# First-expert activation staging in the routing and experts block: PSUM reads by the scalar and vector engines, the raw SBUF copies, and their semaphores

A Trainium2 kernel in raw Bass, reviewed for correctness before it was run.

## The reference

~~~python
import numpy as np
import jax
import jax.numpy as jnp
def _softmax(x, axis=-1):
    return jax.nn.softmax(x, axis=axis)
def _gelu(x):
    return jax.nn.gelu(x, approximate=True)
def _silu(x):
    return jax.nn.silu(x)
def _sigmoid(x):
    return jax.nn.sigmoid(x)
def _layernorm(x, axis=-1, eps=1e-05):
    m = jnp.mean(x, axis=axis, keepdims=True)
    v = jnp.var(x, axis=axis, keepdims=True)
    return (x - m) / jnp.sqrt(v + eps)
def _scatter_add(tgt, idx, src, axis=0):
    return tgt.at[idx].add(src)
def _segment_sum(src, seg, n):
    return jax.ops.segment_sum(src, seg, n)
kernel_name = 'mk_adaln_ffn_d1_seqx_r2_9d275b'
def setup_inputs(seed: int=0):
    np.random.seed(seed)
    _w = jnp.asarray
    def _rec_inputs():
        import jax
        import jax.numpy as jnp
        _rk = jax.random.key(seed)
        x = -0.0002928 + 1 * jax.random.normal(jax.random.fold_in(_rk, 1), (16, 512, 512), jnp.float32)
        _lenS = 512 - jax.random.randint(jax.random.fold_in(_rk, 7), (16,), 0, max(1, 512 // 4) + 1, jnp.int32)
        _lenS2 = 512 - jax.random.randint(jax.random.fold_in(_rk, 8), (16,), 0, max(1, 512 // 4) + 1, jnp.int32)
        fside_16xSxS_0 = -5.72187e-05 + 0.999849 * jax.random.normal(jax.random.fold_in(_rk, 11), (16, 512, 512), jnp.float32)
        cond_64 = -0.0265395 + 0.99382 * jax.random.normal(jax.random.fold_in(_rk, 13), (16, 64), jnp.float32)
        _validS = jnp.arange(512)[None, :] < _lenS[:, None]
        _validS2 = jnp.arange(512)[None, :] < _lenS2[:, None]
        _causal = jnp.tril(jnp.ones((512, 512), dtype=bool))
        mask_BxS_bk0 = jnp.logical_not(jnp.broadcast_to(_validS[:, :], (16, 512)))
        return (x, fside_16xSxS_0, cond_64, mask_BxS_bk0)
    x, fside_16xSxS_0, cond_64, mask_BxS_bk0 = _rec_inputs()
    def _L0_cond_setup():
        import jax, jax.numpy as jnp
        import numpy as np
        B, N, DIM, H, DH = (2, 1024, 512, 16, 64)
        INNER = H * DH
        EPS = 1e-05
        def layernorm(x, g):
            mean = jnp.mean(x, axis=-1, keepdims=True)
            var = jnp.var(x, axis=-1, keepdims=True)
            return (x - mean) * jax.lax.rsqrt(var + EPS) * g
        key = jax.random.key(seed)
        ks = jax.random.split(key, 10)
        x = jax.random.normal(ks[0], (B, N, DIM), dtype=jnp.float32)
        attn_bias = jax.random.normal(ks[1], (H, N, N), dtype=jnp.float32)
        mask = jax.random.randint(ks[2], (B, N), 0, 2).astype(bool)
        g_in = jnp.ones((DIM,), dtype=jnp.float32)
        null_attn_bias = jax.random.normal(ks[3], (H,), dtype=jnp.float32)
        null_kv = jax.random.normal(ks[4], (2, DH), dtype=jnp.float32)
        Wq = jax.random.normal(ks[5], (DIM, INNER), dtype=jnp.float32) * 0.02
        Wkv = jax.random.normal(ks[6], (DIM, 2 * DH), dtype=jnp.float32) * 0.02
        Wo = jax.random.normal(ks[7], (INNER, DIM), dtype=jnp.float32) * 0.02
        g_out = jnp.ones((DIM,), dtype=jnp.float32)
        return {'x': x, 'attn_bias': attn_bias, 'mask': mask, 'g_in': g_in, 'null_attn_bias': null_attn_bias, 'null_kv': null_kv, 'Wq': Wq, 'Wkv': Wkv, 'Wo': Wo, 'g_out': g_out}
    _L0_cond_all = _L0_cond_setup()
    _L0_cond_in = {k: v for k, v in _L0_cond_all.items() if k in ('g_in', 'null_attn_bias', 'Wq', 'Wkv', 'Wo', 'g_out')}
    del _L0_cond_all
    def _L0_ffn_setup():
        import jax, jax.numpy as jnp
        import numpy as np
        import math
        B, L, D = (4, 2048, 512)
        F = 2048
        E = 16
        CAP_FACTOR = 1.0
        EPS = 1e-05
        key = jax.random.key(seed)
        ks = jax.random.split(key, 8)
        std = 0.02
        return {'x': jax.random.normal(ks[0], (B, L, D), dtype=jnp.float32), 'norm_weight': jnp.ones((D,), dtype=jnp.float32), 'router_weight': jax.random.normal(ks[1], (E, D), dtype=jnp.float32) * std, 'router_bias': jnp.zeros((E,), dtype=jnp.float32), 'fc1_weight': jax.random.normal(ks[2], (E, F, D), dtype=jnp.float32) * std, 'fc1_bias': jnp.zeros((E, F), dtype=jnp.float32), 'fc2_weight': jax.random.normal(ks[3], (E, D, F), dtype=jnp.float32) * std, 'fc2_bias': jnp.zeros((E, D), dtype=jnp.float32)}
    _L0_ffn_all = _L0_ffn_setup()
    _L0_ffn_in = {k: v for k, v in _L0_ffn_all.items() if k in ('norm_weight', 'router_weight', 'router_bias', 'fc1_weight', 'fc1_bias', 'fc2_weight', 'fc2_bias')}
    del _L0_ffn_all
    return {'x': x, 'fside_16xSxS_0': fside_16xSxS_0, 'cond_64': cond_64, 'mask_BxS_bk0': mask_BxS_bk0, 'L0_cond_g_in': _L0_cond_in['g_in'], 'L0_cond_null_attn_bias': _L0_cond_in['null_attn_bias'], 'L0_cond_Wq': _L0_cond_in['Wq'], 'L0_cond_Wkv': _L0_cond_in['Wkv'], 'L0_cond_Wo': _L0_cond_in['Wo'], 'L0_cond_g_out': _L0_cond_in['g_out'], 'L0_ffn_norm_weight': _L0_ffn_in['norm_weight'], 'L0_ffn_router_weight': _L0_ffn_in['router_weight'], 'L0_ffn_router_bias': _L0_ffn_in['router_bias'], 'L0_ffn_fc1_weight': _L0_ffn_in['fc1_weight'], 'L0_ffn_fc1_bias': _L0_ffn_in['fc1_bias'], 'L0_ffn_fc2_weight': _L0_ffn_in['fc2_weight'], 'L0_ffn_fc2_bias': _L0_ffn_in['fc2_bias']}
def reference(x, fside_16xSxS_0, cond_64, mask_BxS_bk0, L0_cond_g_in, L0_cond_null_attn_bias, L0_cond_Wq, L0_cond_Wkv, L0_cond_Wo, L0_cond_g_out, L0_ffn_norm_weight, L0_ffn_router_weight, L0_ffn_router_bias, L0_ffn_fc1_weight, L0_ffn_fc1_bias, L0_ffn_fc2_weight, L0_ffn_fc2_bias):
    import jax
    import jax.numpy as jnp
    def _L0_cond_ref(x, attn_bias, mask, g_in, null_attn_bias, null_kv, Wq, Wkv, Wo, g_out):
        import jax, jax.numpy as jnp
        import numpy as np
        B, N, DIM, H, DH = (2, 1024, 512, 16, 64)
        INNER = H * DH
        EPS = 1e-05
        def layernorm(x, g):
            mean = jnp.mean(x, axis=-1, keepdims=True)
            var = jnp.var(x, axis=-1, keepdims=True)
            return (x - mean) * jax.lax.rsqrt(var + EPS) * g
        b, n, _ = x.shape
        scale = DH ** (-0.5)
        xn = layernorm(x, g_in)
        q = (xn @ Wq).reshape(b, n, H, DH).transpose(0, 2, 1, 3) * scale
        kv = xn @ Wkv
        k, v = (kv[..., :DH], kv[..., DH:])
        nk = jnp.broadcast_to(null_kv[0], (b, 1, DH))
        nv = jnp.broadcast_to(null_kv[1], (b, 1, DH))
        k = jnp.concatenate([nk, k], axis=1)
        v = jnp.concatenate([nv, v], axis=1)
        sim = jnp.einsum('bhid,bjd->bhij', q, k)
        null_col = jnp.broadcast_to(null_attn_bias[:, None, None], (H, n, 1))
        bias = jnp.concatenate([null_col, attn_bias], axis=-1)
        sim = sim + bias
        neg = -jnp.finfo(sim.dtype).max
        j = n + 1
        causal_mask = jnp.triu(jnp.ones((n, j), dtype=bool), k=j - n + 1)
        sim = jnp.where(causal_mask, neg, sim)
        mask_p = jnp.pad(mask, ((0, 0), (1, 0)), constant_values=True)
        sim = jnp.where(mask_p[:, None, None, :], sim, neg)
        attn = jax.nn.softmax(sim, axis=-1)
        out = jnp.einsum('bhij,bjd->bhid', attn, v)
        out = out.transpose(0, 2, 1, 3).reshape(b, n, INNER)
        out = out @ Wo
        return layernorm(out, g_out)
    def _L0_ffn_ref(x, norm_weight, router_weight, router_bias, fc1_weight, fc1_bias, fc2_weight, fc2_bias):
        import jax, jax.numpy as jnp
        import numpy as np
        import math
        B, L, D = (4, 2048, 512)
        F = 2048
        E = 16
        CAP_FACTOR = 1.0
        EPS = 1e-05
        b, l, d = x.shape
        n_tokens = b * l
        n_experts = router_weight.shape[0]
        capacity = max(1, math.ceil(CAP_FACTOR * n_tokens / n_experts))
        top_k = min(capacity, n_tokens)
        xf = x.reshape(n_tokens, d)
        rms = jnp.sqrt(jnp.mean(xf * xf, axis=-1, keepdims=True) + EPS)
        xn = xf / rms * norm_weight
        logits = xn @ router_weight.T + router_bias
        probs = jax.nn.softmax(logits, axis=-1)
        _, idx = jax.lax.top_k(logits.T, top_k)
        xe = xn[idx]
        h = jnp.einsum('ecd,efd->ecf', xe, fc1_weight) + fc1_bias[:, None, :]
        h = jax.nn.gelu(h, approximate=False)
        y = jnp.einsum('ecf,edf->ecd', h, fc2_weight) + fc2_bias[:, None, :]
        gates = jnp.take_along_axis(probs.T, idx, axis=1)
        flat_idx = idx.reshape(-1)
        contrib = (y * gates[:, :, None]).reshape(-1, d)
        output = jnp.zeros((n_tokens, d), dtype=x.dtype).at[flat_idx].add(contrib)
        gate_sums = jnp.zeros((n_tokens, 1), dtype=x.dtype).at[flat_idx].add(gates.reshape(-1, 1))
        assigned = gate_sums > 0
        output = jnp.where(assigned, output / jnp.where(assigned, gate_sums, 1.0), output)
        return output.reshape(b, l, d)
    x = x + _L0_ffn_ref(_L0_cond_ref(x, fside_16xSxS_0, mask_BxS_bk0, L0_cond_g_in, L0_cond_null_attn_bias, cond_64, L0_cond_Wq, L0_cond_Wkv, L0_cond_Wo, L0_cond_g_out), L0_ffn_norm_weight, L0_ffn_router_weight, L0_ffn_router_bias, L0_ffn_fc1_weight, L0_ffn_fc1_bias, L0_ffn_fc2_weight, L0_ffn_fc2_bias)
    return x
_drawn_inputs = setup_inputs
def setup_inputs(seed=0):
    import zlib
    import numpy as np
    out = dict(_drawn_inputs(seed))
    spreads = {'L0_cond_g_in': (1.0, 0.6),
     'L0_cond_g_out': (1.0, 0.54),
     'L0_ffn_norm_weight': (1.0, 0.6),
     'L0_ffn_router_bias': (0.0, 0.8),
     'L0_ffn_fc1_bias': (0.0, 0.677),
     'L0_ffn_fc2_bias': (0.0, 0.363)}
    factors = {}
    for name, (base, spread) in spreads.items():
        noise = np.random.default_rng([zlib.crc32(name.encode()), seed]).standard_normal(out[name].shape)
        drawn = base * np.exp(spread * noise) if base else spread * noise
        out[name] = jnp.asarray(drawn.astype(out[name].dtype))
    for name, factor in factors.items():
        out[name] = (out[name] * factor).astype(out[name].dtype)
    return out
~~~

## The kernel before

This version failed with a data race:

~~~text
PsumBankConflict: PSUM bank conflict (core 0): DVE READ(experts_b_y0) and the earlier Activation READ(experts_b_y0) both use PSUM bank 3, partitions 0-31, and nothing orders them: the earlier instruction is Activation instruction #719 and engine DVE is only synchronized with Activation instructions through #717. Two engines may not access one 2048-byte PSUM bank within the same 32-partition quadrant at the same time, reads included and whether or not their bytes overlap (here partitions 0-127 on Activation and 0-127 on DVE): the bank is one single-ported RAM per partition and the hardware does not arbitrate. On trn2 the NEFF runs to completion and NRT reports TRAINIUM_NC_ERROR_TYPE_PSUM_COLLISION (NRT_EXEC_COMPLETED_WITH_ERR, code 1004), a colliding read can return corrupted data and a colliding Activation or DVE write is mostly dropped; measured for every pairing of a PE write, an Activation read or write and a DVE read or write in one block, clean across quadrants and across banks. Order the two with a semaphore wait, or put them on different banks. (neuron-cc's scheduler fences such pairs, in a pass concourse does not run; Tile serializes the accesses to each PSUM bank.)
Prior Instruction I-8009 : ACT Activation out=[dt.float32@experts_x_raw_set+512:[[2048, 128], [1, 512]]] in=[dt.float32@experts_b_y0_set:[[512, 128], [1, 512]], 0, 1, 0] func=ActivationFunctionType.Copy  update:S[experts_x_raw_ready]+=2
[cut]
~~~

Parts that the change does not touch are left out, as marked.

~~~python
from contextlib import ExitStack
import concourse.bass as bass
import concourse.mybir as mybir
from concourse.alu_op_type import AluOpType as ALU
F32 = mybir.dt.float32
F32R = mybir.dt.float32r
BF16 = mybir.dt.bfloat16
I32 = mybir.dt.int32
U32 = mybir.dt.uint32
U8 = mybir.dt.uint8
I16 = mybir.dt.int16
U16 = mybir.dt.uint16
ACT = mybir.ActivationFunctionType
AX_X = mybir.AxisListType.X
P = 128
B, S, D = 16, 512, 512
H, DH = 16, 64
E, F = 16, 2048
N = B * S
NT = N // P
QT = S // P
KD = D // P
KO = H * DH // P
CAP = N // E
CT = CAP // P
FT = F // P
GH = 4
NG = H // GH
SCALE = DH ** -0.5
EPS = 1e-5
MASKED = -1e30
NONE = NT
KCOLS = 8
DEPTH = 7
NPAIR = 256
EP = E + 2
CLEARED = 54
ATTEND_SIGNALS = {
# ... lines 39 to 69 left out
def make_lists(nc, ctx, io, keep):
    with ExitStack() as scope:
        def sb(name, shape, dt=F32):
            return scope.enter_context(nc.sbuf_tensor("lists_" + name, shape, dt))
        def sem(name):
            return ctx.enter_context(nc.semaphore("lists_" + name))
# ... lines 76 to 91 left out
        diag = sb("diag", [P, NT * QT])
        begin = sb("begin", [P, NT])
        hit_k = sb("hit_k", [P, 2, NT * QT])
        junk = sb("junk", [P, NT * QT])
# ... lines 96 to 104 left out
        with nc.Block() as block:
# ... lines 106 to 161 left out
            def _(dve):
# ... lines 163 to 184 left out
                ranks = rank_k[:, :].rearrange("p (t k) -> p t k", k=QT)
                step.step(nc.vector.tensor_reduce(begin[:, :], seen_pair[:, :, :], AX_X, ALU.add))
                step.step(nc.vector.tensor_tensor(begin[:, :], ranks[:, :, QT - 1], begin[:, :], ALU.subtract))
                step.step(nc.vector.tensor_tensor(carry[:, :].rearrange("p (t k) -> p t k", k=QT), ranks,
                                                  spread(begin[:, :], [P, NT, QT]), ALU.subtract))
                step.inc(nc.vector.tensor_scalar(carry[:, :], carry[:, :], 1.0, None, ALU.is_gt))
                dve.wait_ge(iotas_done, 4)
# ... lines 192 to 223 left out
def attend(nc, ctx, io, keep):
    with ExitStack() as scope:
        def sb(name, shape, dt=F32):
            return scope.enter_context(nc.sbuf_tensor("attend_" + name, shape, dt))
# ... lines 228 to 268 left out
        bank = [scope.enter_context(nc.psum_tensor(f"attend_bank{n}", [P, 512], F32)) for n in range(8)]
# ... lines 270 to 309 left out
        CONSTANTS = 9
# ... lines 311 to 1068 left out
def route_and_experts(nc, ctx, io, keep):
    HALF = CAP // 2
    Q = FT // 2
    G = E * Q
    A11, A12, A22, S1, S2, S3, S4 = range(7)
    B11, B22, B21, T1, T3, T2, T4 = range(7)
    RAW_B12, RAW_B11, RAW_B22, RAW_B21 = range(4)
    J = NT // (P // E)
    L = P // E
    W = J * P
    HW = W // 2
    ROUNDS = 16
    HALVES = ROUNDS // 2
    CUT = 384
    UNIT = 2.0 ** -16
    LA, LB = 32, CAP // 32
    WHOLE = 1.5 * 2 ** 23
    SOURCE, WEIGHT, TOKEN = range(3)
    with ExitStack() as scope:
        scope.enter_context(nc.allow_low_precision(reason="counts are whole numbers up to 1024"))
        def sb(name, shape, dt=F32):
            return scope.enter_context(nc.sbuf_tensor("experts_" + name, shape, dt))
        def sem(name):
            return ctx.enter_context(nc.semaphore("experts_" + name))
        def bank(name):
            return scope.enter_context(nc.psum_tensor("experts_" + name, [P, 512], F32))
# ... lines 1095 to 1108 left out
        x_lo = sb("x_lo", [P, 2, 7, 2, HALF], F32R)
        x_raw = sb("x_raw", [P, 4, 2, HALF])
        b1 = sb("b1_sb", [P, E, FT])
        b1_now = sb("b1_now", [P, FT])
# ... lines 1113 to 1138 left out
        halves = [t[:, :, :].rearrange("p a b -> p (a b)")[:, n * W:(n + 1) * W] for t in (rows, y) for n in range(2)]
        halves += [x_raw[:, :, :, :].rearrange("p a k t -> p (a k t)")[:, n * W:(n + 1) * W] for n in range(2)]
        lg, val, zero, rank_e, mirror, key = halves
        rank_g, low, greater, rest, equal = lg, val, val, mirror, key
# ... lines 1143 to 1156 left out
        limit = [sb("limit_hi", [P, 4]), sb("limit_lo", [P, 4])]
        next_limit = sb("next_limit", [P, 4])
        met = sb("met", [P, 4])
        steps = sb("steps", [P, 1])
        base = sb("base", [P, 1])
        found = [sb("found_hi", [P, 1]), sb("found_lo", [P, 1])]
        share = sb("share", [P, 1])
        same_r, same_h, ident_r = [h_lo[:, 0, 0, n * P:(n + 1) * P] for n in range(3)]
        same_i, same, before = p1_copy[:, 0:P].bitcast(I32), p1_copy[:, P:2 * P], p5_copy[:, 0:P]
        tile_id = sb("tile_id", [P, NT])
        source = sb("source", [P, NT])
        b_val, b_pos = b_y[0:2], b_y[2:4]
        b_met, b_gt, b_eq = b_a, b_b, b_c
        b_b11, b_b21, b_b12, b_b22 = b_y
        hot_b = zero.bitcast(BF16)[:, 0:NT * LB].rearrange("p (t b) -> p t b", b=LB)
        lg_ready = sem("lg_ready")
        val_turned, val_ready, key_ready, low_ready = sem("val_turned"), sem("val_ready"), sem("key_ready"), sem("low_ready")
        iota_ready, same_int, same_ready, before_ready = (
            sem("iota_ready"), sem("same_int"), sem("same_ready"), sem("before_ready"))
        counted_d, counted_a, summed = sem("counted_d"), sem("counted_a"), sem("summed")
        limit_ready, next_limit_ready, met_ready = sem("limit_ready"), sem("next_limit_ready"), sem("met_ready")
        shifted, exp_ready = sem("shifted"), sem("exp_ready")
        gt_ranked, eq_ranked, gt_summed, eq_summed = (
            sem("gt_ranked"), sem("eq_ranked"), sem("gt_summed"), sem("eq_summed"))
        flag_ready, pos_turned, pos_read, meta_ready, meta_out = (
            sem("flag_ready"), sem("pos_turned"), sem("pos_read"), sem("meta_ready"), sem("meta_out"))
        r_step, r_soft = sem("r_step"), sem("r_soft")
        first_hot, first_from, first_part = sem("first_hot"), sem("first_from"), sem("first_part")
        first_hi, first_lo, weight_step = sem("first_hi"), sem("first_lo"), sem("weight_step")
        first_rows = [sem(f"first_rows{c}") for c in range(CT)]
        by_row = keep["logits"][:, 0:NT, :].rearrange("p (l j) e -> p j l e", j=J)
        lg_by_row = lg.rearrange("p (j l e) -> p j l e", l=L, e=E)
        high = key.bitcast(I16).rearrange("p (w two) -> p w two", two=2)[:, :, 1]
        low_bits = key.bitcast(U16).rearrange("p (w two) -> p w two", two=2)[:, :, 0]
        def searched(n):
            return high if n < HALVES else rest
        def step_of(n):
            return 4.0 ** (HALVES - 1 - n) if n < HALVES else UNIT * 4.0 ** (ROUNDS - 1 - n)
        def limits(n):
            return limit[0] if n < HALVES else limit[1]
        w1_in = [sem(f"w1_in{slot}") for slot in range(2)]
        w2_in = [sem(f"w2_in{slot}") for slot in range(2)]
        b1_in, b1_ready, b2_in = sem("b1_in"), sem("b1_ready"), sem("b2_in")
        s_done, w1_hi_done, w1_lo_done = sem("s_done"), sem("w1_hi_done"), sem("w1_lo_done")
        w2_hi_done, w2_lo_done = sem("w2_hi_done"), sem("w2_lo_done")
        product_done, copy_done, sum_done = sem("product_done"), sem("copy_done"), sem("sum_done")
        gelu_done, h_hi_done, h_lo_done = sem("gelu_done"), sem("h_hi_done"), sem("h_lo_done")
        fc2_done, y_ready, y_based, y_scaled, y_added = (
            sem("fc2_done"), sem("y_ready"), sem("y_based"), sem("y_scaled"), sem("y_added"))
        hot_step, hot_ready, list_summed, name_ready, list_ready, list_moved = (
            sem("hot_step"), sem("hot_ready"), sem("list_summed"), sem("name_ready"), sem("list_ready"),
            sem("list_moved"))
        meta_in, rows_in, rows_id_ready, next_ready = sem("meta_in"), sem("rows_in"), sem("rows_id_ready"), sem("next_ready")
        ids_ready, weight_ready = sem("ids_ready"), sem("weight_ready")
        x_turned, x_raw_ready, t_ready = sem("x_turned"), sem("x_raw_ready"), sem("t_ready")
        x_hi_ready, x_lo_ready = sem("x_hi_ready"), sem("x_lo_ready")
        passed, x_copied = sem("passed"), sem("x_copied")
        def side_of(tensor, side, blocks):
            return tensor[:, bass.ds(side, 1), blocks, :, :].rearrange("p o b k t -> p (o b k t)")
        with nc.Block() as block:
            @block.sync
            def _(sp):
# ... lines 1219 to 1237 left out
                sp.wait_ge(meta_ready, 2)
                sp.wait_ge(x_turned, KD)
                for n in range(L):
                    sp.dma_start(keep["meta_dram"].rearrange("(p t) c -> p t c", t=NT)[:, n * J:(n + 1) * J, :],
# ... lines 1242 to 1266 left out
            def _(pool):
# ... lines 1268 to 1296 left out
                def fetch_rows(n):
# ... lines 1298 to 1300 left out
                    if not first:
                        pool.wait_ge(x_turned, n * KD)
                        alone(pool, passed)
                    for c in range(CT):
# ... lines 1305 to 1367 left out
                            move_list(e + 2)
                        elif q == 8:
                            fetch_meta(e + 2)
                    add_rows(e)
                    weight_sums(e * (Q // 2) + (Q + 4) // 2, e * Q + (Q + 4), 0)
                    pool.wait_ge(y_added, (e + 1) * CT * 16)
                    adopt(e + 1)
                for q in range(3, Q - 2):
                    weight_sums((E - 1) * (Q // 2) + (q + 2) // 2, (E - 1) * Q + q + 2, q % 2)
                add_rows(E - 1)
                pool.wait_ge(y_added, E * CT * 16)
                pool.wait_ge(meta_in, (E + 1) * CT * 16)
            @block.scalar
            def _(act):
                def split_w1_raw(turn, slot):
                    act.wait_ge(w1_in[slot], (turn + 1) * 16)
                    nc.scalar.activation(w1_hi[:, slot, 0:3, :], w1_raw[:, slot, 1:4, :], ACT.Copy).then_inc(w1_hi_done, 1)
                def split_w1_sums(g, slot):
                    act.wait_ge(s_done, (g + 1) * 4)
                    nc.scalar.activation(w1_hi[:, slot, 3:7, :], s_raw[:, slot, :, :], ACT.Copy)\
                        .then_inc(w1_hi_done, 1)
                def x_copy(n, k, source):
                    first = RAW_B12 if k < 2 else RAW_B22
                    act.wait_ge(x_turned, n * KD + k + 1)
                    nc.scalar.activation(x_raw[:, first:first + 2, k % 2, :],
                                         source[:, :].rearrange("p (b t) -> p b t", t=HALF), ACT.Copy)\
                        .then_inc(x_raw_ready, 1)
                def split_x_raw(n, side):
                    act.wait_ge(x_raw_ready, (n + 1) * KD)
                    alone(act, passed)
                    nc.scalar.activation(side_of(x_hi, side, slice(B11, T1)),
                                         x_raw[:, RAW_B11:, :, :].rearrange("p b k t -> p (b k t)"), ACT.Copy)\
                        .then_inc(x_hi_ready, 1)
                def split_x_sums(n, side):
                    act.wait_ge(t_ready, (n + 1) * 8)
                    alone(act, passed)
                    nc.scalar.activation(side_of(x_hi, side, slice(T1, T4 + 1)),
                                         y[:, :, :].rearrange("p b n -> p (b n)"), ACT.Copy).then_inc(x_hi_ready, 1)
                def scale_row(n, c):
                    act.wait_ge(weight_ready, n + 1)
                    act.wait_ge(y_based, CT + n * CT + c + 1)
                    nc.scalar.activation(y[:, c, :], y[:, c, :], ACT.Copy, scale=weight[:, c:c + 1]).then_inc(y_scaled, 1)
                def adopt_b1(e):
                    nc.scalar.activation(b1_now[:, :], b1[:, bass.ds(e, 1), :].rearrange("p o f -> p (o f)"), ACT.Copy)\
                        .then_inc(b1_ready, 1)
                def first_split(out, source):
                    nc.scalar.activation(side_of(x_hi, 0, slice(out, out + 1)), source, ACT.Copy).then_inc(first_hi, 1)
                def first_sum_split(out, ready):
                    act.wait_ge(t_ready, ready)
                    first_split(out, y[:, out - T1, :])
                def first_raw(out, source):
                    nc.scalar.activation(x_raw[:, out, :, :].rearrange("p k t -> p (k t)"), source, ACT.Copy)\
                        .then_inc(x_raw_ready, 2)
                def period(e, q, g, turn, ahead=True, begin=(), middle=(), end=()):
                    slot = q % 2
                    act.wait_ge(product_done, g * 7 + 1)
                    nc.scalar.activation(p1_copy[:, :], b_a[:, 0:HALF], ACT.Copy).then_inc(copy_done, 1)
                    for extra in begin:
                        extra()
                    act.wait_ge(product_done, 3 if isinstance(g, int) and g == 0 else g * 7 + 2)
                    nc.scalar.activation(p5_copy[:, :], b_b[:, 0:HALF], ACT.Copy).then_inc(copy_done, 1)
                    if ahead:
                        split_w1_raw(turn + (1 if q % 2 else 0), 1 - slot)
                        split_w1_sums(g + 1, 1 - slot)
                    act.wait_ge(product_done, g * 7 + 4)
                    nc.scalar.activation(u2_copy[:, :], b_a[:, 0:HALF], ACT.Copy).then_inc(copy_done, 1)
                    for extra in middle:
                        extra()
                    act.wait_ge(w2_in[slot], (turn + 1) * 16)
                    if not (isinstance(g, int) and g == 0):
                        act.wait_ge(fc2_done, g)
                    nc.scalar.activation(w2_hi[:, slot, :], w2_raw[:, slot, :], ACT.Copy).then_inc(w2_hi_done, 1)
                    if q == 0:
                        act.wait_ge(b1_ready, e + 1)
                    act.wait_ge(sum_done, g * 3 + 2)
                    nc.scalar.activation(h[:, 0, :], h[:, 0, :], ACT.Gelu,
                                         bias=b1_now[:, 2 * q:2 * q + 1]).then_inc(gelu_done, 1)
                    act.wait_ge(gelu_done, g * 3 + 1)
                    nc.scalar.activation(h_hi[:, slot, 0, :], h[:, 0, :], ACT.Copy).then_inc(h_hi_done, 1)
                    act.wait_ge(sum_done, g * 3 + 3)
                    nc.scalar.activation(h[:, 1, HALF:CAP], h[:, 1, HALF:CAP], ACT.Gelu,
# ... lines 1449 to 1455 left out
                        extra()
                for a in range(2):
                    act.wait_ge(val_turned, a + 1)
                    nc.scalar.activation(val[:, a * HW:(a + 1) * HW], b_val[a][:, :], ACT.Copy).then_inc(val_ready, 1)
                act.wait_ge(key_ready, 2)
                for n in range(ROUNDS):
                    act.wait_ge(limit_ready, n + 1)
                    for k, cols, out in ((1, slice(0, W), slice(0, W)), (3, slice(CUT, W), slice(W, 2 * W - CUT))):
                        nc.scalar.activation(reached_a[:, out], searched(n)[:, cols], ACT.Sign, bias=limits(n)[:, k:k + 1],
                                             scale=-1.0, accum_out=count_a[:, k:k + 1]).then_inc(counted_a, 1)
                    if n == 1:
                        nc.scalar.activation(low, low_bits, ACT.Copy, scale=UNIT).then_inc(low_ready, 1)
                    elif n == 6:
                        act.wait_ge(shifted, 4)
                        nc.scalar.activation(gate[:, :, :], gate[:, :, :], ACT.Exp).then_inc(exp_ready, 1)
                    elif n == 8:
                        split_w1_raw(0, 0)
                    elif n == 9:
                        split_w1_sums(0, 0)
                for a in range(2):
                    half = slice(a * NT // 2, (a + 1) * NT // 2)
                    act.wait_ge(first_hot, a + 1)
                    nc.scalar.activation(named[:, half, 2, :], hot_b[:, half, :], ACT.Copy, scale=part_id[:, 0:1])\
                        .then_inc(first_part, 1)
                act.wait_ge(b1_in, 16)
                nc.scalar.activation(warm[:, :], b1[:, 0, 0:1], ACT.Gelu).then_inc(passed, 1)
                adopt_b1(0)
                act.wait_ge(x_turned, 1)
                first_split(B11, b_b11[:, :])
                act.wait_ge(x_turned, 2)
                first_split(B21, b_b21[:, :])
                first_raw(RAW_B11, b_b11[:, :])
                act.wait_ge(x_turned, 3)
                first_raw(RAW_B12, b_b12[:, :])
                first_sum_split(T1, 2)
                first_sum_split(T2, 4)
                def first_b22():
                    act.wait_ge(x_turned, 4)
                    first_split(B22, b_b22[:, :])
                period(0, 0, 0, 0, begin=(first_b22, lambda: first_sum_split(T3, 6), lambda: first_sum_split(T4, 8)))
                with act.Fori(0, E - 1) as e:
                    side = act.snap((e + 1) % 2)
                    for q in range(1, Q):
                        middle, end = (), ()
                        if q == 4:
                            middle = (lambda: x_copy(e + 1, 0, b_c),)
                            end = (lambda: x_copy(e + 1, 1, b_turn),)
                        elif q == 5:
                            middle = (lambda: x_copy(e + 1, 2, b_c),)
                            end = (lambda: x_copy(e + 1, 3, b_turn),)
                        elif q == 6:
                            middle = (lambda: split_x_raw(e + 1, side),)
                            end = (lambda: split_x_sums(e + 1, side),)
                        elif q == Q - 1:
                            end = (lambda: adopt_b1(e + 1),)
                        period(e, q, e * Q + q, e * (Q // 2) + q // 2, middle=middle, end=end)
                    period(e + 1, 0, e * Q + Q, e * (Q // 2) + Q // 2,
                           end=tuple(lambda c=c: scale_row(e, c) for c in range(CT)))
                for q in range(1, Q):
                    g = (E - 1) * Q + q
                    period(E - 1, q, g, g // 2, ahead=q < Q - 1)
                for c in range(CT):
                    scale_row(E - 1, c)
            @block.vector
            def _(dve):
                def split_w1(g, slot, part):
                    dve.wait_ge(w1_hi_done, g * 2 + part + 1)
                    of, source = ((slice(0, 3), w1_raw[:, slot, 1:4, :]), (slice(3, 7), s_raw[:, slot, :, :]))[part]
# ... lines 1524 to 1560 left out
                def weigh(n):
                    dve.wait_ge(meta_in, (n + 1) * CT * 16)
                    nc.vector.tensor_reduce(chosen_sum[:, :], rows_meta[:, :, :], AX_X, ALU.add).then_inc(weight_step, 1)
                    dve.wait_ge(weight_step, n * 4 + 1)
                    nc.vector.tensor_scalar(none_chosen[:, :], chosen_sum[:, :], 0.0, None, ALU.is_equal).then_inc(weight_step, 1)
                    dve.wait_ge(weight_step, n * 4 + 2)
                    nc.vector.tensor_tensor(chosen_sum[:, :], chosen_sum[:, :], none_chosen[:, :], ALU.add).then_inc(weight_step, 1)
                    dve.wait_ge(weight_step, n * 4 + 3)
                    nc.vector.reciprocal(chosen_sum[:, :], chosen_sum[:, :]).then_inc(weight_step, 1)
                    dve.wait_ge(weight_step, n * 4 + 4)
                    if not (isinstance(n, int) and n == 0):
                        dve.wait_ge(weight_ready, n)
# ... lines 1573 to 1579 left out
                        dve.wait_ge(list_moved, n * 16)
                    tile, origin = [b_turn[0:LA, f * LB:(f + 1) * LB].rearrange("a (q c) -> a q c", c=CT) for f in range(2)]
                    part = name_f[:, :].rearrange("a (q c) -> a q c", c=CT)
                    for f, left, by, right in ((SOURCE, origin, P, part), (WEIGHT, part, NT, tile), (TOKEN, tile, P, part)):
                        nc.vector.scalar_tensor_tensor(list_i[:, :, f, :], left, float(by), right, ALU.mult, ALU.add)\
                            .then_inc(list_ready, 1)
                def split_x_raw(n, side):
                    dve.wait_ge(x_hi_ready, (n - 1) * 2 + 1)
                    nc.vector.tensor_tensor(side_of(x_lo, side, slice(B11, T1)),
                                            x_raw[:, RAW_B11:, :, :].rearrange("p b k t -> p (b k t)"),
                                            f32(side_of(x_hi, side, slice(B11, T1))), ALU.subtract).then_inc(x_lo_ready, 1)
                def split_x_sums(n, side):
                    dve.wait_ge(x_hi_ready, (n - 1) * 2 + 2)
                    nc.vector.tensor_tensor(side_of(x_lo, side, slice(T1, T4 + 1)),
                                            y[:, :, :].rearrange("p b n -> p (b n)"),
                                            f32(side_of(x_hi, side, slice(T1, T4 + 1))), ALU.subtract).then_inc(x_lo_ready, 1)
                def x_sum(out, k, left, right):
                    nc.vector.tensor_tensor(y[:, out - T1, k * HALF:(k + 1) * HALF], left, right, ALU.subtract)\
                        .then_inc(t_ready, 1)
                def sum_at(n, k):
                    return y[:, n - T1, k * HALF:(k + 1) * HALF]
                def first_sum(out, left, right):
                    nc.vector.tensor_tensor(y[:, out - T1, :], left, right, ALU.subtract).then_inc(t_ready, 2)
                def first_low(out, source, ready):
                    dve.wait_ge(first_hi, ready)
                    nc.vector.tensor_tensor(side_of(x_lo, 0, slice(out, out + 1)), source,
                                            f32(side_of(x_hi, 0, slice(out, out + 1))), ALU.subtract).then_inc(first_lo, 1)
                def x_first(n, k, source):
                    dve.wait_ge(x_raw_ready, n * KD + k + 1)
                    x_sum(T1, k, source[:, 0:HALF], x_raw[:, RAW_B11, k, :])
                def x_others(n, k, source):
                    dve.wait_ge(x_raw_ready, n * KD + k + 3)
                    x_sum(T3, k, source[:, 0:HALF], x_raw[:, RAW_B12, k, :])
                    dve.wait_ge(t_ready, n * 8 + k + 1)
                    x_sum(T2, k, source[:, 0:HALF], sum_at(T1, k))
                    dve.wait_ge(t_ready, n * 8 + 4 + 3 * k)
                    x_sum(T4, k, source[:, HALF:CAP], sum_at(T2, k))
                def base_row(n, c):
                    dve.wait_ge(weight_ready, n + 1)
                    dve.wait_ge(b2_in, (n + 1) * 16)
                    if c < CT - 1:
                        dve.wait_ge(y_ready, n * (CT - 1) + c + 1)
                    else:
                        dve.wait_ge(fc2_done, 1 + (n + 1) * Q)
                    nc.vector.tensor_tensor(y[:, c, :], b_y[c][:, :], b2[:, :], ALU.add).then_inc(y_based, 1)
                def period(q, g, ahead=True, middle=(), end=()):
                    slot = q % 2
                    dve.wait_ge(product_done, g * 7 + 3)
                    dve.wait_ge(copy_done, g * 3 + 1)
                    if not (isinstance(g, int) and g == 0):
                        dve.wait_ge(fc2_done, g)
                        dve.wait_ge(h_lo_done, g * 2)
                    nc.vector.tensor_tensor(h[:, 0, 0:HALF], p1_copy[:, :], b_c[:, 0:HALF], ALU.add)\
                        .then_inc(sum_done, 1)
                    if ahead:
                        for part in range(2):
                            split_w1(g + 1, 1 - slot, part)
                    dve.wait_ge(product_done, g * 7 + 5)
                    dve.wait_ge(copy_done, g * 3 + 3)
                    nc.vector.tensor_tensor(h[:, 0, HALF:CAP], u2_copy[:, :], b_b[:, 0:HALF], ALU.add)\
# ... lines 1640 to 1777 left out
                    step.step(nc.vector.tensor_scalar(pos_a[:, which, :], place[:, which, :], WHOLE, -WHOLE, ALU.add, ALU.add))
                    step.step(nc.vector.tensor_tensor(pos_b[:, which, :], place[:, which, :], pos_a[:, which, :], ALU.subtract))
                def chosen(a):
                    held = gate[:, tiles(a, 2), :].rearrange("p t e -> p (t e)")
                    nc.vector.scalar_tensor_tensor(held, b_pos[a][:, :], 0.0, held, ALU.is_lt, ALU.mult).then_inc(meta_ready, 1)
                first, others = slice(0, 1), slice(1, E)
                for a in range(2):
                    dve.wait_ge(pos_turned, a + 1)
                    step.inc(places(first, a))
                step.wait()
                soft.wait()
                digits(first)
                dve.sem_inc(y_based, CT)
                for a in range(2):
                    first_list(a)
                split_w1(0, 0, 0)
                name(0)
                for a in range(2):
                    step.inc(places(others, a))
                for a in range(2):
                    chosen(a)
                step.wait()
                dve.wait_ge(meta_ready, 2)
                dve.sem_inc(pos_read, 1)
                digits(others)
                split_w1(0, 0, 1)
                hot(1, 0)
                hot(1, 1)
                first_low(B11, b_b11[:, :], 1)
                first_low(B21, b_b21[:, :], 2)
                dve.wait_ge(x_turned, 3)
                dve.wait_ge(x_raw_ready, 2)
                first_sum(T1, b_b12[:, :], x_raw[:, RAW_B11, :, :].rearrange("p k t -> p (k t)"))
                dve.wait_ge(x_turned, 4)
                dve.wait_ge(t_ready, 2)
                first_sum(T2, b_b22[:, :], y[:, T1 - T1, :])
                first_low(T1, y[:, T1 - T1, :], 3)
                dve.wait_ge(x_raw_ready, 4)
                first_sum(T3, b_b22[:, :], x_raw[:, RAW_B12, :, :].rearrange("p k t -> p (k t)"))
                dve.wait_ge(t_ready, 4)
                first_sum(T4, b_b21[:, :], y[:, T2 - T1, :])
                first_low(T2, y[:, T2 - T1, :], 4)
                first_low(B22, b_b22[:, :], 5)
                first_low(T3, y[:, T3 - T1, :], 6)
                first_low(T4, y[:, T4 - T1, :], 7)
                dve.sem_inc(y_based, CT)
                period(0, 0)
                hot(1, 2)
                hot(1, 3)
                weigh(0)
                name(1)
                with dve.Fori(0, E - 1) as e:
                    side = dve.snap((e + 1) % 2)
                    for q in range(1, Q):
                        middle, end = (), ()
                        if q == 2:
                            end = (lambda: hot(e + 2, 0), lambda: hot(e + 2, 1))
                        elif q == 3:
                            middle = (lambda: weigh(e + 1),)
                            end = (lambda: hot(e + 2, 2), lambda: hot(e + 2, 3))
                        elif q == 4:
                            middle = (lambda: x_first(e + 1, 0, b_c),)
                            end = (lambda: x_first(e + 1, 1, b_turn),)
                        elif q == 5:
                            middle = (lambda: x_others(e + 1, 0, b_c),)
                            end = (lambda: x_others(e + 1, 1, b_turn),)
                        elif q == 6:
                            middle = (lambda: name(e + 2),)
                            end = (lambda: split_x_raw(e + 1, side),)
                        elif q == 7:
                            middle = (lambda: split_x_sums(e + 1, side),)
                        period(q, e * Q + q, middle=middle, end=end)
                    period(0, e * Q + Q, middle=(lambda: base_row(e, 0),),
                           end=tuple(lambda c=c: base_row(e, c) for c in range(1, CT)))
                for q in range(1, Q):
                    period(q, (E - 1) * Q + q, ahead=q < Q - 1)
                for c in range(CT):
                    base_row(E - 1, c)
            @block.tensor
            def _(pe):
# ... lines 1858 to 1871 left out
                def turn(n, k, target):
                    if k == 0:
                        pe.wait_ge(rows_in, n * CT * 16)
                    for i, c in enumerate((2, 3, 0, 1)):
                        last = nc.tensor.transpose(target[:, i * P:(i + 1) * P], rows[:, c, k * P:(k + 1) * P],
                                                   keep["ident"][:, :])
                    last.then_inc(x_turned, 1)
                def product(target, slot, w, side, x, first, last_in):
                    for k in range(2):
# ... lines 1881 to 1900 left out
                def fc2_first(e, q, g):
# ... lines 1902 to 1905 left out
                    fc2(e, q, 1, 0)
                def period(e, q, g, side, rows=None, after_c0=None, after_p4=None, turned=None):
                    slot = q % 2
                    if rows is not None:
# ... lines 1910 to 1912 left out
                    pe.wait_ge(w1_lo_done, g * 2 + 1)
                    product(b_a, slot, A11, side, B11, True, False)
                    if q == 0:
                        pe.wait_ge(x_lo_ready, (e - 1) * 2 + 2)
                    pe.wait_ge(w1_lo_done, g * 2 + 2)
                    product(b_b, slot, S1, side, T1, True, False)
                    if turned is not None:
                        turned()
# ... lines 1921 to 1923 left out
                    pe.wait_ge(copy_done, g * 3 + 1)
                    product(b_a, slot, S2, side, T2, False, False)
                    if rows is not None:
                        fc2(*rows, 0, 1)
                    if after_c0 is not None:
                        after_c0()
                    pe.wait_ge(copy_done, g * 3 + 2)
                    product(b_b, slot, S4, side, B22, False, True)
                    pe.wait_ge(copy_done, g * 3 + 3)
                    product(b_a, slot, S3, side, T3, False, False)
                    if rows is not None:
                        fc2(*rows, 1, 1)
                        fc2(*rows, 0, 2)
                    pe.wait_ge(sum_done, g * 3 + 3)
                    product(b_a, slot, A22, side, T4, False, True)
                    if after_p4 is not None:
                        after_p4()
# ... lines 1941 to 1990 left out
                for c in range(CT):
# ... lines 1992 to 1994 left out
                    for k in range(KD):
                        target = ((b_b11, b_b21), (b_b12, b_b22))[c // 2][k // 2]
                        at = (k % 2) * HALF + (c % 2) * P
                        last = nc.tensor.transpose(target[:, at:at + P], rows[:, c, k * P:(k + 1) * P], keep["ident"][:, :])
                        if c % 2 == 1 and k % 2 == 1:
                            last.then_inc(x_turned, 1)
                pe.wait_ge(w1_lo_done, 1)
                pe.wait_ge(first_lo, 1)
                product(b_a, 0, A11, 0, B11, True, False)
                pe.wait_ge(first_lo, 2)
                product(b_c, 0, A12, 0, B21, True, True)
                pe.wait_ge(w1_lo_done, 2)
                pe.wait_ge(first_lo, 3)
                product(b_b, 0, S1, 0, T1, True, False)
                pe.wait_ge(copy_done, 1)
                pe.wait_ge(first_lo, 4)
                product(b_a, 0, S2, 0, T2, False, False)
                pe.wait_ge(copy_done, 2)
                pe.wait_ge(first_lo, 5)
                product(b_b, 0, S4, 0, B22, False, True)
                pe.wait_ge(copy_done, 3)
                pe.wait_ge(first_lo, 6)
                product(b_a, 0, S3, 0, T3, False, False)
                pe.wait_ge(sum_done, 3)
                pe.wait_ge(first_lo, 7)
                product(b_a, 0, A22, 0, T4, False, True)
                pe.wait_ge(list_ready, 3)
                make_list(1)
                with pe.Fori(0, E - 1) as e:
                    side = pe.snap(e % 2)
                    for q in range(1, Q):
# ... lines 2026 to 2031 left out
                        elif q == 6:
                            after_c0 = lambda: list_after(e + 2)
                            turned = lambda: pe.wait_ge(t_ready, (e + 1) * 8 + 5)
                        period(e, q, e * Q + q, side, (e, q - 1), after_c0, after_p4, turned)
                    side = pe.snap((e + 1) % 2)
                    period(e + 1, 0, e * Q + Q, side, (e, Q - 1))
                for q in range(1, Q):
                    period(E - 1, q, (E - 1) * Q + q, (E - 1) % 2, (E - 1, q - 1))
                fc2_first(E - 1, Q - 1, G - 1)
                for c in range(1, CT):
                    for f in range(2):
                        fc2(E - 1, Q - 1, f, c)
def program(nc, io):
    ctx = ExitStack()
    with ctx:
        def sb(name, shape, dt=F32):
            return ctx.enter_context(nc.sbuf_tensor(name, shape, dt))
        keep = {
# ... lines 2050 to 2052 left out
            "xn_filled": ctx.enter_context(nc.semaphore("xn_filled")),
            "xn_dram": nc.dram_tensor("xn_dram", [(NT + 1) * P, D], F32).ap(),
            "meta_dram": nc.dram_tensor("meta_dram", [N, E], F32).ap(),
            "weight_dram": nc.dram_tensor("weight_dram", [4 * KO, P], F32).ap(),
            "kl_dram": nc.dram_tensor("kl_dram", [NPAIR, KCOLS], I32).ap(),
        }
        with ExitStack() as scope:
            def sa(name, shape, dt=F32):
                return scope.enter_context(nc.sbuf_tensor(name, shape, dt))
# ... lines 2062 to 2075 left out
            for at, (name, n) in enumerate(ATTEND_SIGNALS.items()):
                holder = scope if at < CLEARED else ctx
                keep["signals"][name] = [holder.enter_context(nc.semaphore(f"attend_{name}{k}")) for k in range(n)]
# ... lines 2079 to 2081 left out
def kernel(x, fside_16xSxS_0, cond_64, mask_BxS_bk0, L0_cond_g_in, L0_cond_null_attn_bias, L0_cond_Wq,
# ... lines 2083 to 2115 left out
    io = {name: nc.dram_tensor("in_" + name, v.shape, mybir.dt.from_np(v.dtype), kind="ExternalInput").ap()
          for name, v in arrays.items()}
    io["out"] = nc.dram_tensor("out", (N, D), F32, kind="ExternalOutput").ap()
# ... lines 2119 to 2122 left out
~~~

## The change

For the first expert, the scalar engine now copies the turned blocks B11, B12 and B22 out of PSUM into `x_raw`. The vector engine forms the low halves and the Strassen-style sums from those SBUF copies, so the two engines no longer read one PSUM bank together. A dedicated semaphore, `first_raw_ready`, counts the three copies. `x_raw_ready` then counts only the experts handled in the loop, and its waits are rebased by one expert.

~~~diff
--- before.py
+++ after.py
@@ -1181,9 +1181,9 @@
         flag_ready, pos_turned, pos_read, meta_ready, meta_out = (
             sem("flag_ready"), sem("pos_turned"), sem("pos_read"), sem("meta_ready"), sem("meta_out"))
         r_step, r_soft = sem("r_step"), sem("r_soft")
         first_hot, first_from, first_part = sem("first_hot"), sem("first_from"), sem("first_part")
-        first_hi, first_lo, weight_step = sem("first_hi"), sem("first_lo"), sem("weight_step")
+        first_raw_ready, first_hi, first_lo, weight_step = sem("first_raw_ready"), sem("first_hi"), sem("first_lo"), sem("weight_step")
         first_rows = [sem(f"first_rows{c}") for c in range(CT)]
         by_row = keep["logits"][:, 0:NT, :].rearrange("p (l j) e -> p j l e", j=J)
         lg_by_row = lg.rearrange("p (j l e) -> p j l e", l=L, e=E)
         high = key.bitcast(I16).rearrange("p (w two) -> p w two", two=2)[:, :, 1]
@@ -1392,9 +1392,9 @@
                     nc.scalar.activation(x_raw[:, first:first + 2, k % 2, :],
                                          source[:, :].rearrange("p (b t) -> p b t", t=HALF), ACT.Copy)\
                         .then_inc(x_raw_ready, 1)
                 def split_x_raw(n, side):
-                    act.wait_ge(x_raw_ready, (n + 1) * KD)
+                    act.wait_ge(x_raw_ready, n * KD)
                     alone(act, passed)
                     nc.scalar.activation(side_of(x_hi, side, slice(B11, T1)),
                                          x_raw[:, RAW_B11:, :, :].rearrange("p b k t -> p (b k t)"), ACT.Copy)\
                         .then_inc(x_hi_ready, 1)
@@ -1416,9 +1416,9 @@
                     act.wait_ge(t_ready, ready)
                     first_split(out, y[:, out - T1, :])
                 def first_raw(out, source):
                     nc.scalar.activation(x_raw[:, out, :, :].rearrange("p k t -> p (k t)"), source, ACT.Copy)\
-                        .then_inc(x_raw_ready, 2)
+                        .then_inc(first_raw_ready, 1)
                 def period(e, q, g, turn, ahead=True, begin=(), middle=(), end=()):
                     slot = q % 2
                     act.wait_ge(product_done, g * 7 + 1)
                     nc.scalar.activation(p1_copy[:, :], b_a[:, 0:HALF], ACT.Copy).then_inc(copy_done, 1)
@@ -1480,20 +1480,19 @@
                 act.wait_ge(b1_in, 16)
                 nc.scalar.activation(warm[:, :], b1[:, 0, 0:1], ACT.Gelu).then_inc(passed, 1)
                 adopt_b1(0)
                 act.wait_ge(x_turned, 1)
+                first_raw(RAW_B11, b_b11[:, :])
                 first_split(B11, b_b11[:, :])
                 act.wait_ge(x_turned, 2)
                 first_split(B21, b_b21[:, :])
-                first_raw(RAW_B11, b_b11[:, :])
                 act.wait_ge(x_turned, 3)
                 first_raw(RAW_B12, b_b12[:, :])
+                act.wait_ge(x_turned, 4)
+                first_raw(RAW_B22, b_b22[:, :])
                 first_sum_split(T1, 2)
                 first_sum_split(T2, 4)
-                def first_b22():
-                    act.wait_ge(x_turned, 4)
-                    first_split(B22, b_b22[:, :])
-                period(0, 0, 0, 0, begin=(first_b22, lambda: first_sum_split(T3, 6), lambda: first_sum_split(T4, 8)))
+                period(0, 0, 0, 0, begin=(lambda: first_split(B22, b_b22[:, :]), lambda: first_sum_split(T3, 6), lambda: first_sum_split(T4, 8)))
                 with act.Fori(0, E - 1) as e:
                     side = act.snap((e + 1) % 2)
                     for q in range(1, Q):
                         middle, end = (), ()
@@ -1604,12 +1603,12 @@
                     dve.wait_ge(first_hi, ready)
                     nc.vector.tensor_tensor(side_of(x_lo, 0, slice(out, out + 1)), source,
                                             f32(side_of(x_hi, 0, slice(out, out + 1))), ALU.subtract).then_inc(first_lo, 1)
                 def x_first(n, k, source):
-                    dve.wait_ge(x_raw_ready, n * KD + k + 1)
+                    dve.wait_ge(x_raw_ready, (n - 1) * KD + k + 1)
                     x_sum(T1, k, source[:, 0:HALF], x_raw[:, RAW_B11, k, :])
                 def x_others(n, k, source):
-                    dve.wait_ge(x_raw_ready, n * KD + k + 3)
+                    dve.wait_ge(x_raw_ready, (n - 1) * KD + k + 3)
                     x_sum(T3, k, source[:, 0:HALF], x_raw[:, RAW_B12, k, :])
                     dve.wait_ge(t_ready, n * 8 + k + 1)
                     x_sum(T2, k, source[:, 0:HALF], sum_at(T1, k))
                     dve.wait_ge(t_ready, n * 8 + 4 + 3 * k)
@@ -1802,23 +1801,23 @@
                 digits(others)
                 split_w1(0, 0, 1)
                 hot(1, 0)
                 hot(1, 1)
-                first_low(B11, b_b11[:, :], 1)
+                raw_b11, raw_b12, raw_b22 = [x_raw[:, b, :, :].rearrange("p k t -> p (k t)") for b in (RAW_B11, RAW_B12, RAW_B22)]
+                dve.wait_ge(first_raw_ready, 1)
+                first_low(B11, raw_b11, 1)
                 first_low(B21, b_b21[:, :], 2)
-                dve.wait_ge(x_turned, 3)
-                dve.wait_ge(x_raw_ready, 2)
-                first_sum(T1, b_b12[:, :], x_raw[:, RAW_B11, :, :].rearrange("p k t -> p (k t)"))
-                dve.wait_ge(x_turned, 4)
+                dve.wait_ge(first_raw_ready, 2)
+                first_sum(T1, raw_b12, raw_b11)
+                dve.wait_ge(first_raw_ready, 3)
                 dve.wait_ge(t_ready, 2)
-                first_sum(T2, b_b22[:, :], y[:, T1 - T1, :])
+                first_sum(T2, raw_b22, y[:, T1 - T1, :])
                 first_low(T1, y[:, T1 - T1, :], 3)
-                dve.wait_ge(x_raw_ready, 4)
-                first_sum(T3, b_b22[:, :], x_raw[:, RAW_B12, :, :].rearrange("p k t -> p (k t)"))
+                first_sum(T3, raw_b22, raw_b12)
                 dve.wait_ge(t_ready, 4)
                 first_sum(T4, b_b21[:, :], y[:, T2 - T1, :])
                 first_low(T2, y[:, T2 - T1, :], 4)
-                first_low(B22, b_b22[:, :], 5)
+                first_low(B22, raw_b22, 5)
                 first_low(T3, y[:, T3 - T1, :], 6)
                 first_low(T4, y[:, T4 - T1, :], 7)
                 dve.sem_inc(y_based, CT)
                 period(0, 0)
~~~

## The check

The check is the build for the chip, then a run in the instruction-level simulator with its race detector on. The run must end, and the outputs must be finite and agree with the reference within bounds. The ways it can end:

A. it passes
B. a data race: two accesses to the same memory (SBUF, PSUM or DRAM) that nothing orders, a PSUM bank conflict among them
C. a semaphore race: a wait that different increments can meet, or an increment or clear that is not ordered with a wait and can change what the wait sees
D. deadlock or hang: instructions wait on each other for ever, whether the build finds the cycle, the simulator stops, or the run times out
E. NaN or inf turns up in an output or on the way
F. wrong values: finite, but they differ from the reference by more than the check allows
G. a read of memory that was never written or still holds another tile's data, or an access out of bounds
H. the build refuses the kernel: no space, an operand or instruction that the hardware rules do not allow, or a check of the builder such as low-precision accumulation
I. the chip stops the program with an error

## The review, before the run

**The reported bank conflict.** B11 (`b_y[0]`), B12 and B22 are now read after the turn only by Activation, through `first_raw` and `first_split`. DVE reads only `b_b21`, in `first_low(B21, b_b21[:, :], 2)` and `first_sum(T4, ...)`. Both follow `first_hi >= 2`, which Activation's only read of that bank raises. The PSUM page says two engines reading one bank and quadrant collide, and this pair is now ordered. The PE writes behind these reads are ordered through `x_turned`, directly on ACT and transitively on DVE.

**New semaphore.** ACT raises `first_raw_ready` to 1 (B11), 2 (B12) and 3 (B22). DVE waits for 1, 2 and 3 before the matching reads. Safe.

**Rebased `x_raw_ready`.** It now starts at 0. For n=1 the four `x_copy` calls give 1 to 4. `x_first` waits (n-1)*4+k+1 = 1, 2, `x_others` waits 3, 4, and `split_x_raw` waits n*KD = 4. Correct on every trip. A wait in the omitted lines that kept the old base would hang, but none is visible.

**Deadlock.**
- ACT waits `x_turned >= 4` before T1. PE needs only rows and `pos_read` for that, and DVE raises `pos_read` earlier.
- `first_hi` 5 to 7 come after `product_done` 1, which needs `first_lo` 1 and `w1_lo_done` 1.
- `t_ready` goes 2, 4, 6, 8 ahead of its waits.

No cycle.

**Reuse of `x_raw`.** The new write of RAW_B22 lands in the first half of `key`/`equal`. Those ranks feed the positions, the list and the gathered rows, so `x_turned >= 4` should lie downstream of their readers. The later `x_copy(1, ...)` follows DVE's reads through `sum_done` of period 0.

**Same-engine dependencies on DVE.** T2 waits `t_ready` 2 and T4 waits 4. `first_low(T1)` follows `first_hi` 3, which itself followed `t_ready` 2. Safe.

**Values.** B12-B11, B22-T1, B22-B12 and B21-T2 are unchanged, and the fp32 copies are exact. The shapes are all [P, 512].

**Build.** One more semaphore is taken from the 256 on the core, of which some are reserved. The omitted signal table prevents a full count, so a small risk remains.

**The least trusted place: `y_based`.** It is untouched by the change, but the earlier run stopped before reaching its users. DVE primes it twice:
- `dve.sem_inc(y_based, CT)` after `digits(first)`;
- `dve.sem_inc(y_based, CT)` again before `period(0, 0)`.

That makes 8 before any row is based. `base_row(0, c)` then raises it to 9, 10, 11, 12. In general, `base_row(n, c)` leaves 2*CT + n*CT + c + 1.

ACT's `scale_row` waits `y_based, CT + n * CT + c + 1`, which is 5 to 8 for n=0. All four are already met by the priming. For every n the wait is one whole expert early; the offset fits one priming, not two.

No other visible wait closes this. `weight_ready >= n + 1` is raised by GpSimd's `adopt`, long before. `sum_done` may cover row 0, whose `base_row` is a `middle` step. Rows 1 to 3 run in DVE's `end` list, and the `sum_done` waits shown in ACT's period precede that list.

ACT can therefore run `activation(y[:, c, :], y[:, c, :], ACT.Copy, scale=...)` while `y` still holds the next expert's T sums. DVE then writes `y[:, c, :]` in `base_row`, which waits on PE and the bias but not on that ACT instruction. The two accesses to `y` in SBUF are unordered. The numbers would be wrong too, but the race detector should speak first.

If PE's omitted fc2 wait uses the same one-priming base, it is also early. It could then overwrite `b_y[c]` before DVE reads it, which is again a race. A compensating decrement or a further wait in the omitted lines would save this, and that is unlikely.

Chances: A 0.19, B 0.64, C 0.03, D 0.03, E 0.01, F 0.04, G 0.02, H 0.03, I 0.01.

Forecast: B.

## The result

The version failed with a data race.

~~~text
RaceCondition: Single-core race (core 0)
READ(experts_y_out) without proper synchronization with prior op WRITE(experts_y_out) which is DVE instruction #1018, but this READ is only synchronized with DVE instructions through #1015.
Prior Instruction I-9494 : DVE TensorTensor wait:S[experts_y_ready]>=R[DVE_tmp_9491] out=[dt.float32@experts_y_out_set:[[2048, 128], [1, 512]]] in=[dt.float32@experts_b_y0_set:[[512, 128], [1, 512]], dt.float32@experts_b2_sb_set:[[512, 128], [1, 512]]] op=AluOpType.add  update:S[experts_y_based]++1
Current Instruction I-8493 : ACT Activation wait:S[experts_y_based]>=R[Activation_tmp_8399] out=[dt.float32@experts_y_out_set:[[2048, 128], [1, 512]]] in=[dt.float32@experts_y_out_set:[[2048, 128], [1, 512]], 0, dt.float32@experts_weight_set:[[4, 128], [1, 1]], 0] func=ActivationFunctionType.Copy  update:S[experts_y_scaled]++1
~~~

## The repair

A later version passed the same check. Against the failing version:

~~~diff
--- before.py
+++ after.py
@@ -1780,19 +1780,18 @@
                     held = gate[:, tiles(a, 2), :].rearrange("p t e -> p (t e)")
                     nc.vector.scalar_tensor_tensor(held, b_pos[a][:, :], 0.0, held, ALU.is_lt, ALU.mult).then_inc(meta_ready, 1)
                 first, others = slice(0, 1), slice(1, E)
                 for a in range(2):
                     dve.wait_ge(pos_turned, a + 1)
                     step.inc(places(first, a))
                 step.wait()
                 soft.wait()
                 digits(first)
-                dve.sem_inc(y_based, CT)
                 for a in range(2):
                     first_list(a)
                 split_w1(0, 0, 0)
                 name(0)
                 for a in range(2):
                     step.inc(places(others, a))
                 for a in range(2):
                     chosen(a)
                 step.wait()
~~~

## Why

**The fault.** The semaphore `y_based` is raised by CT twice before any row is based, while its waiter is written for one such rise. CT is `CAP // P`, with CAP = 8192 / 16 = 512, so CT = 4.

The two lines are both `dve.sem_inc(y_based, CT)`. One follows `digits(first)`, the other stands just before `period(0, 0)`. Together they bring the count to 8. Each `base_row(n, c)` adds 1, so when `base_row(n, c)` completes the count is 8 + 4n + c + 1.

The reader is `scale_row`, with `act.wait_ge(y_based, CT + n * CT + c + 1)`, that is 4 + 4n + c + 1. The wait is four counts, or one expert, too low:
- For n = 0 it asks for 5 to 8, and the two primings alone give 8.
- For n ≥ 1, row c asks for 4n + c + 5, the count that `base_row(n - 1, c)` already reaches.

**How the message arises.** The prior instruction adds `experts_b_y0` and `experts_b2_sb` into `experts_y_out` and updates `experts_y_based`. That is `base_row` with c = 0. The current instruction is the Activation copy of the same row, scaled by `experts_weight`, which is `scale_row` with c = 0. Its wait is `wait:S[experts_y_based]>=R[Activation_tmp_8399]`. The threshold sits in a register, which fits the call inside `act.Fori(0, E - 1)`. The message does not name the trip.

Because the wait can be met by earlier increments, it orders ACT only behind those. The other waits on ACT's path reach DVE no further than #1015, and the write is #1018. `weight_ready` reaches n + 1 before the write, since `base_row` waits for it too. So nothing orders the read behind `nc.vector.tensor_tensor(y[:, c, :], b_y[c][:, :], b2[:, :], ALU.add)`, and ACT could scale the old contents of `y`.

**Relation to the change.** The edit touches neither `sem_inc` line, nor `base_row`, nor `scale_row`. The fault stands unchanged in the version before, whose run stopped first at the PSUM bank conflict on `experts_b_y0`. This run reports no such conflict, and the later version, which keeps the `x_raw` staging, passes. The staging, `first_raw_ready` and the rebased `x_raw_ready` waits therefore have nothing to do with this failure.

**The repair.** It deletes one line, the first `dve.sem_inc(y_based, CT)`, and nothing else. The count is then 4 before the rows, and `base_row(n, c)` leaves 4 + 4n + c + 1. That is exactly the number `scale_row(n, c)` waits for, on every trip and in the tail for expert E - 1. Of the increments printed, only DVE's in-order `base_row(n, c)` can supply that last count, so the wait now means what it says. This is a cure: the missing order is restored rather than hidden.

**What stays open.** The line kept is the later one, after DVE's last read of the first expert's turned blocks in the `b_y` banks. The primed value probably serves another waiter, such as a PE wait before fc2 writes into `b_y`, but no such wait is printed. If it counts from one priming, it too was released early in the failing version. The tool stopped at the first race, so this is not shown. Raising `scale_row`'s threshold by CT instead, or dropping the later line, was not run.

## On a chip

Yes, where timing allows: the Trainium skill's architecture page ("The Big Picture") says the engines run in parallel and synchronize only through semaphores. A wait already met holds nothing back. ACT could scale stale contents of `y`, after which DVE would overwrite the row unscaled, giving wrong output rows. How often that timing would occur on hardware is not run.

## The review in hindsight

The forecast was right, and so was the cause. The deciding step was to count `y_based` from its first increment although the change does not touch it: "That makes 8 before any row is based", set against a `scale_row` wait of 5 to 8 for n = 0. It also noted that the earlier run had stopped before reaching the users of this semaphore, so the untouched code had not been tested.

One hedge proved empty. "`sum_done` may cover row 0" left row 0 as possibly safe and put the weight on rows 1 to 3. The tool names row 0: the write reads `experts_b_y0`, and ACT is ordered only three DVE instructions short of it. Where the `middle` step falls among the `sum_done` increments is in lines left out, so the hedge was fair, but it changed nothing in the conclusion.

The remark that a PE wait might also be early is neither confirmed nor refuted by the run.

## What to carry to other kernels

When a kernel failed early and a change moves it past that point, check the semaphores further on as if they were new: the earlier run had not vouched for them. For each counting semaphore, add up every increment from zero, priming `sem_inc` lines included, and compare the count just after the intended producer with the number the waiter asks for. A wait that asks for no more than the count before the producer's own increment can be met by older increments and does not order its engine behind the producer. Priming the same semaphore at two places is a strong reason to do this sum.
